# A change to a kernel

A Trainium2 kernel in raw Bass. Each change is traced through the code before it is run; then its result is given, and at the end why.

## The inputs

From the reference program:

~~~python
kernel_name = 'mk_xattn_ffn_d4_seqx_r4_a3c9ac'
~~~

The reference program's inputs, by name, type and shape:

~~~text
x: float32 [1, 2048, 256]
ctx_768: float32 [1, 1601, 192]
mask_BxS2_bf1: bool [1, 1601]
L0_xattn_Wq: float32 [256, 256]
L0_xattn_bq: float32 [256]
L0_xattn_Wkv: float32 [512, 192]
L0_xattn_bkv: float32 [512]
L0_xattn_Wo: float32 [256, 256]
L0_xattn_bo: float32 [256]
L0_ffn_gate_weight: float32 [16, 256]
L0_ffn_expert_up: float32 [16, 256, 128]
L0_ffn_expert_down: float32 [16, 128, 256]
L0_ffn_shared_up: float32 [256, 512]
L0_ffn_shared_down: float32 [512, 256]
L1_xattn_wq: float32 [256, 256]
L1_xattn_bq: float32 [256]
L1_xattn_wk: float32 [192, 256]
L1_xattn_bk: float32 [256]
L1_xattn_wv: float32 [192, 256]
L1_xattn_bv: float32 [256]
L1_xattn_wo: float32 [256, 256]
L1_xattn_bo: float32 [256]
L1_ffn_router_w: float32 [8, 256]
L1_ffn_w1: float32 [8, 1024, 256]
L1_ffn_b1: float32 [8, 1024]
L1_ffn_w2: float32 [8, 256, 1024]
L1_ffn_b2: float32 [8, 256]
L2_xattn_Wq: float32 [256, 256]
L2_xattn_bq: float32 [256]
L2_xattn_Wk: float32 [256, 192]
L2_xattn_bk: float32 [256]
L2_xattn_Wv: float32 [256, 192]
L2_xattn_bv: float32 [256]
L2_xattn_Wo: float32 [256, 256]
L2_xattn_bo: float32 [256]
L2_ffn_Wg: float32 [256, 8]
L2_ffn_bg: float32 [8]
L2_ffn_We: float32 [8, 256, 256]
L2_ffn_be: float32 [8, 256]
L3_xattn_Wq: float32 [256, 256]
L3_xattn_Wk: float32 [192, 256]
L3_xattn_Wv: float32 [192, 256]
L3_xattn_Wo: float32 [256, 256]
L3_ffn_router_w: float32 [256, 16]
L3_ffn_router_b: float32 [16]
L3_ffn_w_gate: float32 [16, 256, 352]
L3_ffn_w_up: float32 [16, 256, 352]
L3_ffn_w_down: float32 [16, 352, 256]
L3_ffn_sw_gate: float32 [256, 352]
L3_ffn_sw_up: float32 [256, 352]
L3_ffn_sw_down: float32 [352, 256]
~~~

## The kernel

This version passes the check below. Parts that the changes do not touch are left out, as marked.

~~~python
import concourse.bass as bass
from concourse import mybir
from contextlib import ExitStack
T, D, S, DC = 2048, 256, 1601, 192
P = 128
NT = T // P
Q = 512
NQ = T // Q
TPQ = Q // P
NK = (S + P - 1) // P
KREM = S - (NK - 1) * P
NG = 4
# ... lines 13 to 15 left out
CAP = 320
CT = (CAP + P - 1) // P
CLAST = CAP - (CT - 1) * P
TILES = 2 * NT + 7
PLACES = max(16 * CAP, (TILES + 1) * P)
# ... lines 21 to 23 left out
ATT = [dict(dh=16, pw=32, hpg=4, nsub=1), dict(dh=16, pw=32, hpg=4, nsub=1),
       dict(dh=32, pw=64, hpg=2, nsub=2), dict(dh=16, pw=32, hpg=4, nsub=1)]
# ... lines 26 to 30 left out
class Count:
    def __init__(self, sem, n=0):
        self.sem, self.n, self.it, self.per, self.first = sem, n, None, 0, 0
    def loop(self, it, first, per):
        self.it, self.first, self.per, self.start = it, first, per, self.n
    def end(self, trips):
        assert self.n - self.start == self.per, (self.sem, self.n - self.start, self.per)
        self.n, self.it = self.start + trips * self.per, None
    def step(self, more=1):
        self.n += more
    def at(self, back=0):
        v = self.n - back
        assert v > 0, self.sem
        return v if self.it is None or self.per == 0 else (self.it - self.first) * self.per + v
def chunk_of(n, parts):
    return [n * i // parts for i in range(parts + 1)]
def side_schedule(g, hpg, first, last):
    units = hpg * TPQ
# ... lines 49 to 54 left out
    spread = NK if nxt2 else NK - 3
    cut = chunk_of(len(jobs), spread) + [len(jobs)] * (NK - spread)
    slots = [jobs[cut[k]:cut[k + 1]] for k in range(NK)]
# ... lines 58 to 64 left out
def max_jobs(g, hpg, lo, hi):
    return [("max", g, u, c) for u in range(lo, hi) for c in range(4)]
def side_prologue(hpg):
    units = hpg * TPQ
    return max_jobs(0, hpg, 0, units) + [("turn", 0)] + max_jobs(1, hpg, 0, units * 3 // 8)
def projection_order(L, part):
    keys, values = [("key", u) for u in range(8)], [("value", v) for v in range(NK)]
    if L == 0:
        return keys[0:4] if part == 0 else [x for pair in zip(keys[4:8], values[0:4]) for x in pair] + values[4:]
    if L == 2:
        return keys if part == 0 else values
    return [x for pair in zip(keys, values[0:8]) for x in pair] + values[8:] if part == 0 else []
# ... lines 77 to 79 left out
        self.last, self.n = [None, None], 0
    def take(self, kind):
        buf, before = self.n % 2, self.last[self.n % 2]
# ... lines 83 to 85 left out
        self.last[buf] = (self.counts[kind].sem, self.counts[kind].n,
                          self.landed[kind][buf].sem, self.landed[kind][buf].n)
        return buf, before
def build(nc, A, out):
# ... lines 90 to 94 left out
    x_place = nc.dram_tensor("x_place", [PLACES, D], f32, kind="Internal").ap()
    y_place = nc.dram_tensor("y_place", [PLACES, D], f32, kind="Internal").ap()
    m_parts = nc.dram_tensor("m_parts", [4, NG * TPQ * P], bf16, kind="Internal").ap()
    ctx = ExitStack()
    with ctx:
# ... lines 100 to 108 left out
        mask_u8 = sb("mask_u8", [P, NK], u8)
        mask_col = sb("mask_col", [P, NK])
# ... lines 111 to 127 left out
        BQS = sb("bq_scaled", [P, 2])
# ... lines 129 to 137 left out
        with att:
            PR = [sb(f"probs{i}", [P, 2, Q], f32, att) for i in range(4)]
# ... lines 140 to 143 left out
            KS = sb("k_stack", [100, 16, S], bf16, att)
            V = sb("v", [P, NK, 512], f32, att)
# ... lines 146 to 155 left out
        with ln2:
            sb("skip_sums", [P, 4 * 2 * Q + 2 * Q + 16 + Q + NG * Q], f32, ln2)
            sb("skip_keys", [100, 16, S], bf16, ln2)
            sb("skip_values", [P, NK, 512], f32, ln2)
# ... lines 160 to 221 left out
        PS = ctx.enter_context(nc.psum_tensor("ps", [P, 8, 512], f32))
# ... lines 223 to 258 left out
        s_sc = sem("s_sc")
        s_pr = sem("s_pr")
        s_pv = sem("s_pv")
# ... lines 262 to 266 left out
        s_sf = sem("s_sf")
# ... lines 268 to 276 left out
        s_ctc = sem("s_ctc")
        s_by = sem("s_by")
        s_w = [sem(f"s_w{i}") for i in range(2)]
        s_h = sem("s_h")
        s_sg = sem("s_sg")
        s_hr = sem("s_hr")
        s_y = sem("s_y")
        s_yf = sem("s_yf")
        s_z = sem("s_z")
        s_ix = sem("s_ix")
        s_px = sem("s_px")
        s_xe = [sem(f"s_xe{i}") for i in range(2)]
        s_tr = sem("s_tr")
        s_te = sem("s_te")
        s_yc = sem("s_yc")
        s_yd = [sem(f"s_yd{i}") for i in range(2)]
        s_yg = [sem(f"s_yg{i}") for i in range(4)]
        s_we = [sem(f"s_we{e}") for e in range(8)]
        s_wr = sem("s_wr")
        s_ti = sem("s_ti")
        s_up = sem("s_up")
        s_uc = sem("s_uc")
        s_ut = sem("s_ut")
# ... lines 300 to 305 stand in the diff
            eng.drain().then_inc(s_fence, 1)
            eng.wait_ge(s_fence, 5 * n[0])
        def key_rows(k):
            return P if k < NK - 1 else KREM
        def load_keys(eng, L, g):
            dh, nsub, hpg = ATT[L]["dh"], ATT[L]["nsub"], ATT[L]["hpg"]
            done = s_kt[g] if L in (1, 3) else s_ks[g]
            for i, (part, _) in enumerate(PRODUCTS):
                src = k_parts[part].rearrange("(h d) s -> d h s", d=dh)[:, g * hpg:(g + 1) * hpg, :]
                r, sub = (i, 0) if nsub == 1 else (i % 3, i // 3)
                eng.dma_start(KS[r * dh:(r + 1) * dh, 4 * g + sub:4 * g + 4:nsub, :], src).then_inc(done, 16)
        @block.sync
        def _(sp):
            fences = [0]
            wpad = Count(s_wpad)
            kp, qp = Count(s_kp), Count(s_qp)
            kd, qd = [Count(s) for s in s_kd], [Count(s) for s in s_qd]
            staged = Staging({"key": Count(s_kp), "query": Count(s_qp)},
                             {"key": [Count(s) for s in s_kd], "query": [Count(s) for s in s_qd]})
            mp, md, pv = Count(s_mp), Count(s_md), Count(s_pv)
            wf = Count(s_y, Y_FREE)
            px, yc, tr = Count(s_px), Count(s_yc), Count(s_tr)
            def load_attention_weights(L):
                a = ATT[L]
                dh, pw, hpg = a["dh"], a["pw"], a["hpg"]
# ... lines 331 to 341 left out
                for j in range(hpg):
                    loads.append((WO[pw * j:pw * j + dh, :, :],
                                  A[f"wo{L}"].rearrange("(g j d) n -> j d g n", g=NG, j=hpg)[j]))
# ... lines 345 to 350 left out
            def load_constant_rows(L):
                ones_flat = const_rows[0:1, 0:S]
                rows = [(96, mask_row if L == 3 else zero_row)]
                if L in (0, 2):
                    rows += [(97, ones_flat), (98, ones_flat), (99, ones_flat)]
                for row, src in rows:
                    sp.dma_start(KS[row:row + 1, :, :], src.unsqueeze(1).to_broadcast([1, 16, S]))\
# ... lines 358 to 378 left out
            def load_queries(L, t, buf):
                a = ATT[L]
                dh, hpg = a["dh"], a["hpg"]
# ... lines 382 to 384 left out
                if a["nsub"] == 1:
                    for row, (_, part) in enumerate(PRODUCTS):
                        src = q_parts[part].rearrange("(h d) t -> d h t", d=dh)[:, g * hpg:(g + 1) * hpg, cols]
                        sp.dma_start(dst[row * dh:(row + 1) * dh, :, :], src).then_inc(s_ql[buf], 16)
                else:
                    for row, (_, part) in enumerate(PRODUCTS):
                        src = q_parts[part].rearrange("(h d) t -> d h t", d=dh)[:, g * hpg:(g + 1) * hpg, cols]
# ... lines 392 to 394 left out
            def store_max_rows(L, g):
                a = ATT[L]
                units = a["hpg"] * TPQ
# ... lines 398 to 405 left out
                sp.dma_start(QS[g][96:100, 0:4:a["nsub"], :], src).then_inc(s_mr, 16)
# ... lines 407 to 413 left out
            sp.dma_start(mask_u8[:, 0:NK - 1], A["mask"][:, 0:P * (NK - 1)].rearrange("a (k p) -> p (a k)", p=P),
                         allow_slow_non_contiguous=True).then_inc(s_mask, 16)
            sp.dma_start(mask_u8[0:KREM, NK - 1:NK], A["mask"][:, P * (NK - 1):S].rearrange("a p -> p a"),
# ... lines 417 to 431 left out
            for L in range(4):
# ... lines 433 to 452 left out
                pairs = NK * a["hpg"] // 2
                def iteration(it, first, last):
                    for g in range(NG):
                        if not (first and g == 0):
                            pv.step(pairs)
                        if not (last and g > 0):
                            if not (first and g == 0):
                                sp.wait_ge(s_pv, pv.at())
# ... lines 461 to 466 left out
                with sp.Fori(1, NQ - 1) as it:
                    for c, per in ((mp, 4), (md, 64), (pv, NG * pairs)):
                        c.loop(it, 1, per)
                    iteration(it, False, False)
                    for c in (mp, md, pv):
                        c.end(NQ - 2)
                iteration(NQ - 1, False, True)
                pv.step(pairs)
# ... lines 475 to 487 left out
                def load_expert(e, par):
                    def at(name):
                        return A[name][bass.ds(e, 1)].rearrange("a p x -> (a p) x")
# ... lines 491 to 494 left out
                    F = sum(f["ft"]) * (2 if f["gated"] else 1)
# ... lines 496 to 518 left out
                elif L == 1:
# ... lines 520 to 539 left out
                    with sp.Fori(0, TILES // 2 - 1) as i:
                        loops = ((yc, 2), (tr, 2))
                        for c, per in loops:
                            c.loop(i, 0, per)
# ... lines 544 to 546 left out
                        for c, per in loops:
# ... lines 548 to 556 left out
                else:
# ... lines 558 to 561 left out
                    def load_rows(e, par):
                        rows = x_place.rearrange("(e r) d -> e r d", r=CAP)[bass.ds(e, 1)].rearrange("a r d -> (a r) d")
                        full = (CT - 1) * P
                        sp.dma_start(XE[par][:, 0:CT - 1, :], rows[0:full, :].rearrange("(t p) d -> p t d", p=P))\
                          .then_inc(s_xe[par], 16)
                        sp.dma_start(XE[par][0:CLAST, CT - 1, :], rows[full:CAP, :]).then_inc(s_xe[par], 16)
                    def store_answers(e, par):
                        rows = y_place.rearrange("(e r) d -> e r d", r=CAP)[bass.ds(e, 1)].rearrange("a r d -> (a r) d")
                        full = (CT - 1) * P
                        sp.dma_start(rows[0:full, :].rearrange("(t p) d -> p t d", p=P), YE[par][:, 0:CT - 1, :])\
                          .then_inc(s_yd[par], 16)
                        sp.dma_start(rows[full:CAP, :], YE[par][0:CLAST, CT - 1, :]).then_inc(s_yd[par], 16)
# ... lines 574 to 582 left out
                    with sp.Fori(1, 8) as i:
                        loops = ((yc, 2 * CT), (tr, 2))
                        for c, per in loops:
                            c.loop(i, 1, per)
# ... lines 587 to 592 left out
                        for c, per in loops:
# ... lines 594 to 603 left out
        def _(pool):
# ... lines 605 to 665 left out
            for L in range(4):
# ... lines 667 to 717 left out
                if L in (1, 3):
# ... lines 719 to 751 left out
                    used = TILES * P if L == 1 else PLACES
                    for t in range(NT):
                        for r in range(2):
# ... lines 755 to 757 left out
                            pool.indirect_dma_start(yg[k % 4], None, y_place[0:used, :],
# ... lines 759 to 763 left out
        def _(act):
# ... lines 765 to 773 left out
            sc, pv, o, ot, rd, dv = Count(s_sc), Count(s_pv), Count(s_pv), Count(s_ot), Count(s_rd), Count(s_ot)
# ... lines 775 to 782 left out
            def copy_turned(chunks, bank):
                for c in chunks:
                    xt.step()
                    act.wait_ge(s_xt, xt.at())
                    for half in range(2):
                        act.activation(xnT[:, half, c * Q:(c + 1) * Q], PS[:, bank + 2 * (c % 2) + half, :],
# ... lines 789 to 820 left out
            for L in range(4):
                a = ATT[L]
                dh, pw, hpg, nsub = a["dh"], a["pw"], a["hpg"], a["nsub"]
                npair = hpg // 2
# ... lines 825 to 830 left out
                bq.step()
                act.wait_ge(s_bq, bq.at())
                for m in range(2):
                    qj.step()
                    act.wait_ge(s_qj, qj.at())
                    buf = take("query")
                    for dst in (QK[buf][:], QP[buf][:, 0, :]):
                        last = act.activation(dst, PS[:, 7 if m == 0 else 4, :], ACT.Identity,
                                              bias=BQS[:, m:m + 1], scale=scale)
                    last.then_inc(s_qc, 1)
                act.activation(warm[:], zero_col[:], ACT.Exp)
                if L == 0:
                    copy_projections(0, 1)
                for d in range(1, NQ):
                    xt.step()
                    act.wait_ge(s_xt, xt.at())
                    for half in range(2):
                        act.activation(xnT[:, half, d * Q:(d + 1) * Q], PS[:, half, :], ACT.Copy).then_inc(s_xtc, 1)
                    for m in range(2):
                        qj.step()
                        act.wait_ge(s_qj, qj.at())
                        buf, before = staged.take("query")
# ... lines 853 to 873 stand in the diff
                    if ot.n > 1:
                        act.wait_ge(s_ot, ot.at(1))
                    ot.step()
                    act.activation(OS[g % 2][:], PS[:, 4, :], ACT.Copy).then_inc(s_os, 1)
                def widen_reciprocals():
                    rd.step()
                    act.wait_ge(s_rd, rd.at())
                    if dv.n > 0:
                        act.wait_ge(s_ot, dv.at(0))
                    dv.step()
                    act.activation(RDX[:, 0:TPQ * P].rearrange("p (a w) -> p a w", w=pw),
# ... lines 885 to 890 stand in the diff
                            if k == 0 and not (first and g == 0):
                                copy_sums((g - 1) % NG)
                            if k == 3 and not (first and g == 0):
                                widen_reciprocals()
# ... lines 895 to 901 stand in the diff
                        c.end(NQ - 2)
                iteration(False)
                copy_sums(NG - 1)
                widen_reciprocals()
                act.activation(warm[:], zero_col[:], ACT.Sqrt)
                fence(act, fences)
                f = FFN[L]
                E, ft = f["E"], f["ft"]
                PB = (routing_small if L in (0, 2) else routing_large)["prob"]
                combT = combT_small if L == 2 else combT_l1
                root()
                copy_turned(range(NQ), 0)
                lc.step()
                act.wait_ge(s_lc, lc.at())
                act.activation(PB[:, :, 0:E], LG[:, :, 0:E], ACT.Sigmoid if L == 0 else ACT.Exp).then_inc(s_ex, 1)
                if L < 3:
                    copy_projections(L + 1, 0)
                if L in (1, 2):
                    for c in range(NQ):
                        ctc.step()
                        act.wait_ge(s_ct, ctc.at())
                        act.activation(combT[:, c * Q:(c + 1) * Q], PS[0:8, c % 2, :], ACT.Copy).then_inc(s_ctc, 1)
                if L == 2:
                    dn.step(4 * NT)
                elif L == 1:
                    def gelu_tile(i, par):
                        ut.step()
                        act.wait_ge(s_ut, ut.at())
                        for q in range(NF // P):
                            last = act.activation(HB[:, q * P:(q + 1) * P], PS[:, 2 + q // 4, q % 4 * P:(q % 4 + 1) * P],
                                                  ACT.Gelu, bias=BT[:, bass.ds(i, 1), q], scale=1.0)
# ... lines 933 to 942 left out
                else:
                    job = [0]
                    def expert(par):
                        for c in range(NQ):
                            for t, rows in enumerate(ft):
                                h.step()
                                act.wait_ge(s_h, h.at())
                                if f["gated"]:
# ... lines 951 to 953 left out
                                    act.activation(SG[job[0] % 2][0:rows, :], PS[0:rows, 2 * (job[0] % 2), :],
# ... lines 955 to 967 left out
                    if L < 3:
                        loops = ((h, 2 * NQ * len(ft)), (dn, 2 * NT))
                        with act.Fori(0, EA // 2) as i:
                            for c, per in loops:
                                c.loop(i, 0, per)
                            expert(0)
                            expert(1)
                            for c, per in loops:
                                c.end(EA // 2)
                        hr.step(EA * NQ * len(ft))
                    else:
                        def routed(par):
# ... lines 980 to 982 left out
                            for t, rows in enumerate(ft):
# ... lines 984 to 987 left out
                                act.activation(SG[job[0] % 2][0:rows, 0:CAP],
                                               PS[0:rows, 2 * (job[0] % 2), 0:CAP], ACT.Silu).then_inc(s_sg, 1)
                                job[0] += 1
                        loops = ((h, 2 * len(ft)), (hr, 2 * len(ft)), (tr, 2))
                        with act.Fori(0, 8) as i:
                            for c, per in loops:
                                c.loop(i, 0, per)
                            routed(0)
                            routed(1)
                            for c, per in loops:
# ... lines 998 to 1002 left out
        def _(dve):
# ... lines 1004 to 1011 left out
            os_ = Count(s_os)
# ... lines 1013 to 1016 left out
            sf, rx = Count(s_sf), Count(s_rx)
# ... lines 1018 to 1024 left out
            def masks():
                dve.wait_ge(s_mask, 3 * 16)
                link(dve.memset(mask_col[:], 0.0))
                for r, lo, hi in ((P, 0, NK - 1), (KREM, NK - 1, NK)):
                    link(dve.tensor_copy(mask_col[0:r, lo:hi], mask_u8[0:r, lo:hi]))
                    link(dve.tensor_scalar(mask_col[0:r, lo:hi], mask_col[0:r, lo:hi], 1.0, -MASKED,
# ... lines 1031 to 1074 left out
            for t in range(TPQ, NT):
                last = dve.bn_stats(stat[:, t, :], X[:, t, :])
            link(last)
            for L in range(4):
                a = ATT[L]
                dh, pw, hpg, nsub = a["dh"], a["pw"], a["hpg"], a["nsub"]
                units = hpg * TPQ
                statistics_ahead()
                normalize_chunk(0)
                for m in range(2):
                    buf, _ = staged.take("query")
                    qc.step()
                    dve.wait_ge(s_qc, qc.at())
                    split(QK[buf], QP[buf], Q, s_qp)
                for m in range(6):
                    staged.take("query")
                if L == 0:
                    masks()
                    for u in range(4):
                        staged.take("key")
                tab_ready.step()
                dve.wait_ge(s_tab, tab_ready.at())
# ... lines 1097 to 1106 stand in the diff
                        if md.n > 0:
                            dve.wait_ge(s_md, md.at())
                        md.step(16)
                    dve.wait_ge(s_sj, sj.at())
                    if job[0] == "max":
                        _, g, u, c = job
                        ins = dve.reduce_max(MX4[g % 2][:, u, c:c + 1], PS[:, bank, 0:CK[c]], AX.X)
                        ins.then_inc(s_sf, 1)
                        if u == units - 1 and c == 3:
                            dve.wait_ge(s_sf, sf.at())
                            dve.reduce_max(MX[g % 2][:, 0:units], MX4[g % 2][:, 0:units, :], AX.X).then_inc(s_mx, 1)
                    elif job[0] == "turn":
                        neg, rest = MN[0:units, :], MR[0:units, :]
                        dve.tensor_scalar(neg, PS[0:units, bank, 0:P], -1.0, None, ALU.mult).then_inc(s_sf, 1)
                        dve.wait_ge(s_sf, sf.at())
                        link(dve.tensor_copy(MP[0:units, 1, :], neg))
                        link(dve.tensor_tensor(rest, neg, MP[0:units, 1, :], ALU.subtract))
                        link(dve.tensor_copy(MP[0:units, 2, :], rest))
                        dve.tensor_tensor(MP[0:units, 3, :], rest, MP[0:units, 2, :], ALU.subtract).then_inc(s_mp, 1)
                    elif job[0] == "den":
                        g = job[1]
                        if rx.n > 0:
                            dve.wait_ge(s_rx, rx.at(0))
                        rx.step()
                        sums = PS[:, bank, :].rearrange("p (a w) -> p a w", w=pw)[:, :, dh]
                        dve.reciprocal(RD[:, 0:nd], sums).then_inc(s_sf, 1)
                        dve.wait_ge(s_sf, sf.at())
                        dve.sem_inc(s_rd, 1)
                    elif job[0] == "spread":
                        g = job[1]
                        dve.tensor_tensor(OT[:, g, :], OS[g % 2][:], PS[:, bank, :], ALU.mult).then_inc(s_sf, 1)
                        dve.wait_ge(s_sf, sf.at())
                        dve.sem_inc(s_ot, 1)
                    else:
                        t = (it - 1) * TPQ + job[1]
                        x = X[:, bass.ds(t, 1), :].rearrange("p a d -> p (a d)") if not isinstance(t, int) else X[:, t, :]
                        dve.tensor_tensor(x, x, PS[:, bank, 0:D], ALU.add).then_inc(s_sf, 1)
                def sides(jobs, it):
                    for job in jobs:
                        sf.step()
                        side(job, it)
                sides(side_prologue(hpg), 0)
                def iteration(it, first, last):
                    njob[0] = 0
                    for g in range(NG):
                        for k, slot in enumerate(side_schedule(g, hpg, first, last)):
                            sides(slot, it)
                            if last and g == NG - 1 and k < NT - TPQ:
                                if k == 0:
# ... lines 1156 to 1161 stand in the diff
                    for c, p in loops:
                        c.loop(it, 1, p)
                    iteration(it, False, False)
                    for c, p in loops:
                        c.end(NQ - 2)
                iteration(NQ - 1, False, True)
                njob[0] = 0
                sides([("den", NG - 1), ("spread", NG - 1)] + [("out", i) for i in range(TPQ)], NQ)
                dve.wait_ge(s_sf, sf.at())
                for t in range(NT - TPQ, NT):
                    last = dve.bn_stats(stat[:, t, :], X[:, t, :])
                link(last)
                fence(dve, fences)
                f = FFN[L]
                E, ft, topk = f["E"], f["ft"], f["topk"]
                rt = routing_small if L in (0, 2) else routing_large
                PB, SL, MK, RK, WI = (rt[n] for n in ("prob", "sel", "masked", "rank", "within"))
                R1, BIG, T4 = rt["r1"], rt["big"], rt.get("t4")
                normalize_tokens(L == 3)
                for u in range(8 if L < 3 else 0):
                    staged.take("key")
                gl.step({0: 6 * 16, 1: 32, 2: 16, 3: 0}[L])
# ... lines 1184 to 1241 left out
                elif L >= 2:
# ... lines 1243 to 1349 left out
                def expert(e, last=False):
                    for c in range(NQ + 1):
                        if c < NQ and f["gated"]:
                            for t, rows in enumerate(ft):
# ... lines 1354 to 1363 left out
                                dve.tensor_tensor(HT[c % 2][0:rows, t, :], SG[p][0:rows, :],
                                                  PS[0:rows, 2 * p + 1, :], ALU.mult).then_inc(s_hr, 1)
# ... lines 1366 to 1388 left out
                elif L == 1:
# ... lines 1390 to 1394 left out
                    def copy_answers(par, fresh):
                        if not fresh:
# ... lines 1397 to 1412 left out
                    with dve.Fori(1, TILES // 2 - 1) as i:
                        loops = [(up, 4), (y, 2), (yd[0], 16), (yd[1], 16), (tr, 2)]
                        for c, p in loops:
# ... lines 1416 to 1420 left out
                        for c, p in loops:
# ... lines 1422 to 1431 left out
                else:
                    EA = f["EA"]
                    if L < 3:
                        with dve.Fori(0, EA // 2 - 1) as i:
                            loops = [(y, 2 * NT), (yf, 2 * NT)]
                            for c, p in loops:
# ... lines 1438 to 1440 left out
                            for c, p in loops:
# ... lines 1442 to 1446 left out
                    else:
# ... lines 1448 to 1457 left out
                        def products(par):
                            for t, rows in enumerate(ft):
# ... lines 1460 to 1465 left out
                                dve.tensor_tensor(HT[par][0:rows, t, 0:CAP], SG[p][0:rows, 0:CAP],
                                                  PS[0:rows, 2 * p + 1, 0:CAP], ALU.mult).then_inc(s_hr, 1)
# ... lines 1468 to 1470 left out
                        with dve.Fori(1, 8) as i:
                            loops = [(y, 2 * CT), (sg, 2 * len(ft)), (h, 2 * len(ft)), (yd[0], 32), (yd[1], 32)]
                            for c, p in loops:
# ... lines 1474 to 1477 left out
                            for c, p in loops:
# ... lines 1479 to 1483 left out
        def _(pe):
            fences = [0]
            mm = pe.matmul
            xn, xtc, wa, wk = Count(s_xn), Count(s_xtc), Count(s_wa), Count(s_wk)
            kc, vc, qc, qe, xp = Count(s_kc), Count(s_vc), Count(s_qc), Count(s_qe), Count(s_xp)
            ksc, ql, mr = Count(s_ksc), [Count(s) for s in s_ql], Count(s_mr)
            ks_queues = [[Count(s) for s in s_ks], [Count(s) for s in s_kt]]
            pr, use, cs, rx, os_, ot, sf, mx = Count(s_pr), Count(s_pr), Count(s_os), Count(s_rx), Count(s_os), Count(s_ot), Count(s_sf), Count(s_mx)
# ... lines 1492 to 1496 left out
            def turn_chunk(bank, tile):
# ... lines 1498 to 1500 left out
                for half in range(2):
                    for i in range(TPQ):
                        last = pe.transpose(PS[:, bank + half, i * P:(i + 1) * P],
# ... lines 1504 to 1516 left out
            def project_key(u, fresh):
                m, c = u // 4, u % 4
                n = min(Q, S - c * Q)
                if not fresh:
# ... lines 1521 to 1523 left out
                mm(o, WK0[:, cols], C0[:, c * Q:c * Q + n], start=True, stop=False)
                mm(o, WK1[:, cols], C1[:, c * Q:c * Q + n], start=False, stop=True).then_inc(s_kj, 1)
            def project_value(v, fresh):
                if v == 0:
                    pe.wait_ge(s_wa, wa.at())
                if not fresh:
# ... lines 1530 to 1533 left out
                mm(o, C0[:, ks_], WV0[:], start=True, stop=False)
                mm(o, C1[:, ks_], WV1[:], start=False, stop=True).then_inc(s_vj, 1)
            def project_next(L, part):
                if part == 0:
                    wk.step(16 * (3 if L < 3 else 2))
                    hpg = ATT[L]["hpg"]
                    wa.step(16 * (6 + hpg if L < 3 else 3 + hpg))
# ... lines 1541 to 1545 left out
                        project_value(n, n < 2)
            for L in range(4):
                a = ATT[L]
                dh, pw, hpg, nsub = a["dh"], a["pw"], a["hpg"], a["nsub"]
                npair, units = hpg // 2, hpg * TPQ
                if L == 0:
                    pe.wait_ge(s_ctx, 2 * 16)
                    project_next(0, 0)
                turn_chunk(5, lambda i: XNC[:, i, :])
                def project_query(bank, c, m):
                    cols = slice(m * P, (m + 1) * P)
                    mm(PS[:, bank, :], WQ[:, 0, cols], xnT[:, 0, c * Q:(c + 1) * Q], start=True, stop=False)
                    return mm(PS[:, bank, :], WQ[:, 1, cols], xnT[:, 1, c * Q:(c + 1) * Q], start=False, stop=True)
                pe.wait_ge(s_wa, wa.at())
                pe.wait_ge(s_xtc, xtc.at())
                for m in range(2):
                    qc.step()
                    project_query(7 if m == 0 else 4, 0, m).then_inc(s_qj, 1)
                pe.wait_ge(s_qc, qc.at())
                ksc.step({0: 4 * 16, 1: 16, 2: 4 * 16, 3: 16}[L])
                pe.wait_ge(s_ksc, ksc.at())
                ks = ks_queues[L % 2]
                for g in range(NG):
# ... lines 1569 to 1580 stand in the diff
                        if u == 0 and c == 0:
                            pe.wait_ge(s_ql[g], ql[g].at())
                            pe.wait_ge(ks[g].sem, ks[g].at())
                    elif job[0] == "turn":
                        mx.step()
                        pe.wait_ge(s_mx, mx.at())
                    elif job[0] == "den":
                        os_.step()
                        pe.wait_ge(s_os, os_.at())
                    elif job[0] == "spread":
                        rx.step()
                        pe.wait_ge(s_rx, rx.at())
                    elif job[0] == "out" and job[1] == 0:
                        if ot.n > 0:
                            pe.wait_ge(s_ot, ot.at())
                    if njob[0] == 1:
# ... lines 1597 to 1604 stand in the diff
                        j, qt = u // TPQ, u % TPQ
                        last = mm(PS[:, bank, 0:CK[c]], QS[g][0:97, slot_of(j), qt * P:(qt + 1) * P],
                                  KS[0:97, (g * hpg + j) * nsub, CKO[c]:CKO[c] + CK[c]], start=True, stop=True)
                    elif job[0] == "turn":
                        last = pe.transpose(PS[0:units, bank, 0:P], MX[job[1] % 2][:, 0:units], ident[:])
                    elif job[0] == "den":
                        for i in range(TPQ):
                            last = pe.transpose(PS[:, bank, i * P:(i + 1) * P], OS[job[1] % 2][:, i * P:(i + 1) * P], ident[:])
                    elif job[0] == "spread":
                        for i in range(TPQ):
                            last = pe.transpose(PS[:, bank, i * P:(i + 1) * P], RDX[:, i * P:(i + 1) * P], ident[:])
                        ot.step()
                    else:
                        i = job[1]
                        for g in range(NG):
                            last = mm(PS[:, bank, 0:D], OT[:, g, i * P:(i + 1) * P], WO[:, g, :],
                                      start=g == 0, stop=g == NG - 1)
# ... lines 1622 to 1644 stand in the diff
                            last = mm(PS[pw * jj:pw * jj + pw, 4, :],
                                      V[0:r, k, (g * hpg + jj) * pw:(g * hpg + jj) * pw + pw],
                                      PR[used[0] % 4][0:r, i, :], start=k == 0, stop=k == NK - 1,
                                      skip_group_check=True)
                        used[0] += 1
                        last.then_inc(s_pv, 1)
                def turn_ahead(d):
                    if d == 1 and L == 0:
                        pe.wait_ge(s_kc, kc.at())
                    xp.step()
                    pe.wait_ge(s_xp, xp.at())
                    for half in range(2):
                        for i in range(TPQ):
                            last = pe.transpose(PS[:, half, i * P:(i + 1) * P], XNC[:, i, half * P:(half + 1) * P], ident[:])
                    last.then_inc(s_xt, 1)
                    xtc.step(2)
                def query_ahead(d, m):
                    if m == 0:
                        pe.wait_ge(s_xtc, xtc.at())
                        if d == 1 and L == 0:
                            pe.wait_ge(s_vc, vc.at())
                    if d > 1:
                        pe.wait_ge(s_qe, qe.at(1))
                    qe.step()
                    project_query(2 + m, d, m).then_inc(s_qj, 1)
                behind = projection_order(0, 1) if L == 0 else []
                for d in range(1, NQ):
                    behind += [("turn", d), ("query", (d, 0)), ("query", (d, 1))]
                for n, job in enumerate(side_prologue(hpg)):
                    side(job)
                    if n % 3 == 2 and behind:
                        kind, u = behind.pop(0)
                        if kind == "key":
                            project_key(u, False)
                        elif kind == "value":
                            project_value(u, u < 2)
                        elif kind == "turn":
                            turn_ahead(u)
                        else:
                            query_ahead(*u)
# ... lines 1685 to 1691 stand in the diff
                        mr.step(16)
                        pe.wait_ge(s_mr, mr.at())
                        for k, slot in enumerate(side_schedule(g, hpg, first, last)):
                            for job in slot[:2]:
                                side(job)
                            cut = [2 + n for n in chunk_of(max(len(slot) - 2, 0), 2 * npair)]
                            for j in range(npair):
                                for i in range(2):
                                    scores(g, k, j, i)
                                    for job in slot[cut[2 * j + i]:cut[2 * j + i + 1]]:
                                        side(job)
                            if k == 0 and not (first and g == 0):
                                weigh((g - 1) % NG, NK - 1)
                            elif k > 0:
                                if k == 1 and not (first and g == 0):
                                    cs.step()
# ... lines 1708 to 1716 stand in the diff
                    iteration(False, False)
                    for c, p in loops:
                        c.end(NQ - 2)
                iteration(False, True)
                weigh(NG - 1, NK - 1)
                njob[0] = 0
                for job in [("den", NG - 1), ("spread", NG - 1)] + [("out", i) for i in range(TPQ)]:
                    side(job)
                cs.step()
                fence(pe, fences)
                f = FFN[L]
                E, ft = f["E"], f["ft"]
                gl.step({0: 6 * 16, 1: 32, 2: 16, 3: 0}[L])
                combT = combT_small if L == 2 else combT_l1
                WUF, WDF, HTF = (WUS, WDS, HTS) if L == 0 else (WU, WD, HT)
                if L == 0:
                    pe.wait_ge(s_gl, gl.at())
                def logits(c):
                    for t in range(c * TPQ, (c + 1) * TPQ):
                        for k in range(2):
                            last = mm(PS[:, 4, t * E:(t + 1) * E], xnT[:, k, t * P:(t + 1) * P], GW[:, L, k, 0:E],
                                      start=k == 0, stop=k == 1)
# ... lines 1739 to 1749 left out
                if L in (1, 3):
                    sl, n = routing_large["sel"][:, :, 0:E], NT * E
                    mm(PS[:, 1, 0:n].rearrange("p (t e) -> p t e", e=E), tri[:], sl, start=True, stop=True)
                    mm(PS[:, 2, 0:n].rearrange("p (t e) -> p t e", e=E), ones[:], sl, start=True, stop=True)\
# ... lines 1754 to 1756 left out
                if L in (1, 2):
# ... lines 1758 to 1765 left out
                    for t in range(NT):
# ... lines 1767 to 1769 left out
                        mm(PS[:, 4 + t % 4, 0:D], combT[:, t * P:(t + 1) * P], B2[:], start=True, stop=True).then_inc(s_by, 1)
                hj, yj = [0], [0]
                def expert(par):
                    F = sum(ft)
# ... lines 1774 to 1777 left out
                    for c in range(NQ + 1):
                        if c < NQ:
                            at = 0
                            for t, rows in enumerate(ft):
                                if f["gated"]:
                                    if hr.n > 1:
                                        pe.wait_ge(s_hr, hr.at(1))
                                    banks = [(2 * (hj[0] % 2), 0), (2 * (hj[0] % 2) + 1, F)]
                                else:
                                    if hr.n > 3:
                                        pe.wait_ge(s_hr, hr.at(3))
                                    banks = [(hj[0] % 4, 0)]
                                hr.step()
                                hj[0] += 1
                                for b, off in banks:
                                    for k in range(2):
                                        last = mm(PS[0:rows, b, :], up[:, k, off + at:off + at + rows],
                                                  xnT[:, k, c * Q:(c + 1) * Q], start=k == 0, stop=k == 1)
                                at += rows
                                last.then_inc(s_h, 1)
                        if c >= 1:
# ... lines 1799 to 1801 left out
                            for i in range(TPQ):
# ... lines 1803 to 1807 left out
                                for t, rows in enumerate(ft):
                                    last = mm(PS[:, b, 0:D], HTF[(c - 1) % 2][0:rows, t, i * P:(i + 1) * P],
                                              WDF[par][0:rows, t, :], start=t == 0, stop=t == len(ft) - 1)
                                last.then_inc(s_y, 1)
                if L == 2:
                    pe.wait_ge(s_yf, yf.at())
                    with pe.Fori(0, 2) as i:
                        loops = [(yf, 64), (w[0], 16), (w[1], 16)]
                        for c, p in loops:
                            c.loop(i, 0, p)
                        for par in range(2):
                            w[par].step(16)
                            pe.wait_ge(s_w[par], w[par].at())
                            for t in range(NT):
# ... lines 1822 to 1824 left out
                                for k in range(2):
                                    last = mm(PS[:, t % 8, :], xnT[:, k, t * P:(t + 1) * P],
                                              WUS[par][:, k * 512:(k + 1) * 512], start=k == 0, stop=k == 1)
                                last.then_inc(s_y, 1)
                        for c, p in loops:
                            c.end(2)
                elif L == 1:
# ... lines 1832 to 1839 left out
                    def project(e, par, ahead=1):
# ... lines 1841 to 1845 left out
                        for half in range(2):
                            for k in range(2):
                                w1 = WA[:, bass.ds(e, 1), k * NF + half * 512:k * NF + (half + 1) * 512]
                                last = mm(PS[:, half, :], XT1[par][:, k * P:(k + 1) * P],
# ... lines 1850 to 1862 left out
                    def answer(e, par):
                        pe.wait_ge(s_ge, ge.at())
                        for q in range(NF // P):
                            w2 = WA[:, bass.ds(e, 1), 2 * NF + q * D:2 * NF + (q + 1) * D]
                            last = mm(PS[:, 4 + par, 0:D], HB[:, q * P:(q + 1) * P],
# ... lines 1868 to 1877 left out
                    with pe.Fori(1, TILES // 2) as i:
                        loops = [(xe[0], 16), (xe[1], 16), (te, 2), (uc, 4), (ge, 2)]
                        for c, p in loops:
# ... lines 1881 to 1887 left out
                        for c, p in loops:
# ... lines 1889 to 1901 left out
                else:
                    EA = f["EA"]
                    nw = {0: 32, 3: 48}[L]
                    if L < 3:
                        with pe.Fori(0, EA // 2) as i:
                            loops = [(hr, 2 * NQ * len(ft)), (yf, 2 * NT), (w[0], nw), (w[1], nw)]
                            for c, p in loops:
# ... lines 1909 to 1911 left out
                            for c, p in loops:
                                c.end(EA // 2)
                    else:
# ... lines 1915 to 1928 left out
                        def hidden(par):
                            F = sum(ft)
# ... lines 1931 to 1935 left out
                            for t, rows in enumerate(ft):
# ... lines 1937 to 1940 left out
                                for v in range(2):
                                    for k in range(2):
                                        last = mm(PS[0:rows, b + v, 0:CAP], up[:, k, v * F + at:v * F + at + rows],
                                                  XT[par][:, k, :], start=k == 0, stop=k == 1)
                                at += rows
                                last.then_inc(s_h, 1)
                        def answer(par):
                            pe.wait_ge(s_hr, hr.at())
                            for t in range(CT):
# ... lines 1950 to 1953 left out
                                for q, rows in enumerate(ft):
                                    last = mm(PS[0:r, 4 + t % 2, 0:D], HT[par][0:rows, q, t * P:t * P + r],
                                              WD[1 - par][0:rows, q, :], start=q == 0, stop=q == len(ft) - 1)
# ... lines 1957 to 1962 left out
                        with pe.Fori(1, 8) as i:
                            loops = [(hr, 2 * len(ft)), (w[0], nw), (w[1], nw), (xe[0], 32), (xe[1], 32),
                                     (te, 2), (yc, 2 * CT)]
                            for c, p in loops:
# ... lines 1967 to 1971 left out
                            for c, p in loops:
# ... lines 1973 to 2026 left out
~~~

## The check

Each version is built for the chip and then run in the instruction-level simulator with its race detector on. The run must end, and the outputs must be finite and agree with the reference within bounds. A version can fail by a data race, a semaphore race, a deadlock, NaN or inf, wrong values, a read of memory that it has not written, or a refusal by the build. The simulator fills memory that was never written with NaN and refuses most reads of bytes that still belong to an earlier tile.

## Change 1, to the kernel above

~~~diff
--- before.py
+++ after.py
@@ -300,6 +300,7 @@
         s_ge = sem("s_ge")
         s_out = sem("s_out")
         HR_FREE, YF_FREE, Y_FREE = 4, 4, 2 * TPQ
+        SIDE_BANKS = [5, 6, 7, 3]
         block = ctx.enter_context(nc.Block())
         def fence(eng, n):
             n[0] += 1
@@ -853,21 +854,20 @@
                         act.wait_ge(before[0], before[1])
                         act.activation(QK[buf][:], PS[:, 2 + m, :], ACT.Identity, bias=BQS[:, m:m + 1],
                                        scale=scale).then_inc(s_qe, 1)
-                pair = [0]
+                head = [0]
                 def exps(k):
                     r = key_rows(k)
-                    bias = mask_col if L == 3 else None
-                    for j in range(npair):
-                        b = pair[0] % 2
+                    for j in range(hpg):
                         sc.step()
                         act.wait_ge(s_sc, sc.at())
-                        if pv.n > 3:
-                            act.wait_ge(s_pv, pv.at(3))
-                        pv.step()
-                        act.activation(PR[pair[0] % 4][0:r, :, :], PS[0:r, 2 * b:2 * b + 2, :], ACT.Exp,
+                        if j % 2 == 0:
+                            if pv.n > 3:
+                                act.wait_ge(s_pv, pv.at(3))
+                            pv.step()
+                        act.activation(PR[head[0] // 2 % 4][0:r, j % 2, :], PS[0:r, head[0] % 3, :], ACT.Exp,
                                        bias=mask_col[0:r, k:k + 1] if L == 3 else zero_col[0:r, :],
                                        scale=1.0).then_inc(s_pr, 1)
-                        pair[0] += 1
+                        head[0] += 1
                 def copy_sums(g):
                     o.step(NK * npair)
                     act.wait_ge(s_pv, o.at())
@@ -885,6 +885,7 @@
                                    RD[:, 0:TPQ * hpg].unsqueeze(2).to_broadcast([P, TPQ * hpg, pw]),
                                    ACT.Copy).then_inc(s_rx, 1)
                 def iteration(first):
+                    head[0] = 0
                     for g in range(NG):
                         for k in range(NK):
                             exps(k)
@@ -895,7 +896,7 @@
                 iteration(True)
                 with act.Fori(1, NQ - 1) as it:
                     n = NG * NK * npair
-                    for c, per in ((sc, n), (pv, n), (o, n), (ot, NG), (rd, NG), (dv, NG)):
+                    for c, per in ((sc, 2 * n), (pv, n), (o, n), (ot, NG), (rd, NG), (dv, NG)):
                         c.loop(it, 1, per)
                     iteration(False)
                     for c in (sc, pv, o, ot, rd, dv):
@@ -1097,10 +1098,10 @@
                 bq.step()
                 dve.wait_ge(s_bq, bq.at())
                 scale = 0.25 if dh == 16 else 32.0 ** -0.5
-                njob = [0]
+                njob, banks = [0], [3]
                 nd = TPQ * hpg
                 def side(job, it):
-                    bank = 5 + njob[0] % 3
+                    bank = SIDE_BANKS[njob[0] % banks[0]]
                     njob[0] += 1
                     sj.step()
                     if job[0] == "turn":
@@ -1156,6 +1157,7 @@
                                     dve.wait_ge(s_sf, sf.at())
                                 dve.bn_stats(stat[:, k, :], X[:, k, :])
                 per = sum(len(s) for g in range(NG) for s in side_schedule(g, hpg, False, False))
+                banks[0] = 4
                 iteration(0, True, False)
                 with dve.Fori(1, NQ - 1) as it:
                     loops = ((sj, per), (sf, per), (md, 64), (v, 4 * 3), (rx, NG))
@@ -1569,12 +1571,12 @@
                     ks_queues[L % 2][g].step(6 * 16)
                 for q in range(3):
                     ql[q].step(7 * 16)
-                njob, pair, used = [0], [0], [0]
+                njob, banks, head, used = [0], [3], [0], [0]
                 def slot_of(j):
                     return j * nsub
                 def side(job):
-                    bank = 5 + njob[0] % 3
-                    fresh = njob[0] < 3
+                    bank = SIDE_BANKS[njob[0] % banks[0]]
+                    fresh = njob[0] < banks[0]
                     njob[0] += 1
                     if job[0] == "max":
                         _, g, u, c = job
@@ -1597,8 +1599,7 @@
                         if sf.n > 0:
                             pe.wait_ge(s_sf, sf.at(0))
                     elif not fresh:
-                        if sf.n > 2:
-                            pe.wait_ge(s_sf, sf.at(2))
+                        pe.wait_ge(s_sf, sf.at(banks[0] - 1))
                     sf.step()
                     if job[0] == "max":
                         _, g, u, c = job
@@ -1622,23 +1623,24 @@
                     last.then_inc(s_sj, 1)
                 def scores(g, k, j, i):
                     r = key_rows(k)
-                    b = 2 * (pair[0] % 2)
-                    if i == 0:
-                        if pr.n > 1:
-                            pe.wait_ge(s_pr, pr.at(1))
-                        pr.step()
+                    b = head[0] % 3
+                    head[0] += 1
+                    if head[0] == 1:
+                        if pr.n > 0:
+                            pe.wait_ge(s_pr, pr.at())
+                    elif pr.n > 2:
+                        pe.wait_ge(s_pr, pr.at(2))
+                    pr.step()
                     jj = 2 * j + i
                     for sub in range(nsub):
                         rows = 100 if sub == 0 else 96
-                        last = mm(PS[0:r, b + i, :], KS[0:rows, (g * hpg + jj) * nsub + sub, k * P:k * P + r],
+                        last = mm(PS[0:r, b, :], KS[0:rows, (g * hpg + jj) * nsub + sub, k * P:k * P + r],
                                   QS[g][0:rows, slot_of(jj) + sub, :], start=sub == 0, stop=sub == nsub - 1)
-                    if i == 1:
-                        pair[0] += 1
-                        last.then_inc(s_sc, 1)
+                    last.then_inc(s_sc, 1)
                 def weigh(g, k):
                     r = key_rows(k)
                     for j in range(npair):
-                        use.step()
+                        use.step(2)
                         pe.wait_ge(s_pr, use.at())
                         for i in range(2):
                             jj = 2 * j + i
@@ -1685,7 +1687,7 @@
                 assert not behind
                 pe.wait_ge(s_qe, qe.at())
                 def iteration(first, last):
-                    njob[0] = 0
+                    njob[0] = head[0] = 0
                     for g in range(NG):
                         if not (last and g > 0):
                             ql[(g + 3) % 4].step(7 * 16)
@@ -1708,9 +1710,10 @@
                                     pe.wait_ge(s_os, cs.at())
                                 weigh(g, k - 1)
                 njobs = sum(len(s) for g in range(NG) for s in side_schedule(g, hpg, False, False))
+                banks[0] = 4
                 iteration(True, False)
                 with pe.Fori(1, NQ - 1) as it:
-                    loops = [(mr, 64), (pr, NG * NK * npair), (use, NG * NK * npair), (cs, NG), (os_, NG), (ot, NG), (rx, NG),
+                    loops = [(mr, 64), (pr, NG * NK * hpg), (use, NG * NK * hpg), (cs, NG), (os_, NG), (ot, NG), (rx, NG),
                              (sf, njobs), (mx, NG)] + [(c, 7 * 16) for c in ql]
                     for c, p in loops:
                         c.loop(it, 1, p)
~~~

### Trace

1. Hunks in diff order.
 - `SIDE_BANKS = [5, 6, 7, 3]` is a new Python list.
 - ACT `exps`: one activation per head instead of per pair. It touches banks `head[0] % 3`, `PR[head[0] // 2 % 4][.., j % 2, ..]`, s_sc, s_pv, s_pr.
 - ACT `iteration`: `head[0] = 0`; the loop count of sc becomes `2 * n`.
 - DVE `side`: bank from `SIDE_BANKS[njob[0] % banks[0]]`, with `banks` 3, then 4 before `iteration(0, ...)`.
 - PE `side`: the same bank rule, `fresh` below `banks[0]`, wait `sf.at(banks[0] - 1)`.
 - PE `scores`: bank `head[0] % 3`, wait and increment per head.
 - PE `weigh`: `use.step(2)`.
 - PE `iteration`: head reset, `banks[0] = 4`, pr and use per trip become `NG * NK * hpg`.

2. Constants: NK = 13, KREM = 1601 - 1536 = 65, NG = 4, NQ = 4, TPQ = 4. For hpg = 4 a query chunk has 4·13·4 = 208 heads and 104 pairs; for hpg = 2 it has 104 heads and 52 pairs.

3. Do PE and ACT name the same score bank? PE resets `head` and calls `scores(g, k, j, i)` in the order jj = 2j + i, taking `b = head[0] % 3` before the increment. ACT resets `head` and runs `for j in range(hpg)` for each k, incrementing at the end. Head 0 is bank 0, head 1 bank 1, head 3 bank 0, head 207 bank 0 on both sides. 208 % 3 = 1, so rotation would not carry across a `Fori` back edge, but both reset at the top of the body. The banks agree.

4. Can PE overwrite a bank ACT still reads? In the steady part `pe.wait_ge(s_pr, pr.at(2))` precedes `pr.step()`. With N scores counted it waits for N - 2, which covers exp N - 3, the previous user of the same bank. Head 3 of the first chunk waits for 1, exp 0. Heads 1 and 2 at L = 0 need nothing. At a new chunk the rotation jumps: head 207 used bank 0 and new head 0 uses bank 0. There `head[0] == 1` holds after the increment, and `pr.at()` waits for every earlier exp. Heads 1 and 2 then find free banks. This closes it, also for the last chunk.

5. Who used banks 0 to 3 before the first scores? `turn_ahead` writes 0 and 1, and `query_ahead` writes 2 and 3, read by ACT. The wait on `xtc.at()` in `query_ahead(d, 0)` and `pe.wait_ge(s_qe, qe.at())` after the prologue cover all ACT reads. The latter also covers bank 3 for its new user, the side jobs. Prologue side jobs run with `banks` at 3, hence only 5, 6, 7, while query work owns bank 3.

6. Does ACT read a score too early or write PR too early? `last.then_inc(s_sc, 1)` is now per head, after the last `sub`, and `sc.step()` is per head, so each exp waits for its own score. For even j, pair p waits for `pv.at(3)` = p - 3, thus pair p - 4 weighed, the last reader of PR[p % 4]. For odd j the same pair is already covered on the same queue. hpg is even, so j % 2 equals head % 2.

7. Does the head reset break the PR rotation? PE's `used[0]` is not reset per chunk. 104 % 4 = 0 and 52 % 4 = 0, so pair 0 of a new chunk falls on PR[0] either way. PE's lag of npair leaves `used` at 104 - npair when the loop body is traced, and a trip adds 104, again 0 mod 4. The slots agree on every trip.

8. `weigh`: `use.step(2)` makes pair p wait for s_pr ≥ 2(p + 1), both halves done. The first pair waits for 2. PE reads `PR[used[0] % 4][0:r, i, :]` and ACT writes half j % 2. Rows 0:65 at k = 12 are written and read alike.

9. Loop assertions in `Count.end`: pr steps once per score, 4·13·hpg. use takes 2·npair for each of NG·NK weigh calls in the middle body, the same number. ACT sc steps 4·13·hpg = 2n, while pv remains n and o is NG·NK·npair = n. All match. Scope of `banks`: `expert` on PE assigns its own local `banks`, so the list survives and is recreated per L.

10. Side bank reuse: job N in a chunk uses the bank of job N - 4. `sf.at(3)` before `sf.step()` gives total - 3, which covers job total - 4. The first four jobs are fresh: the first takes the `njob[0] == 1` branch and waits for all earlier s_sf, so jobs 1 to 3 (banks 6, 7, 3) are free. In the prologue, `sf.at(2)` at job 3 is at least 1, so the dropped guard cannot trip `assert v > 0`. In the tail (den, spread, four out) both engines reset `njob` with `banks` at 4; job 4 uses bank 5 and waits for job 0. DVE's s_sf increment is attached to the instruction reading the bank in every kind.

11. Bank conflicts: the Trainium skill's PSUM page says two engines on one bank and quadrant collide. ACT reads 0 to 2 and 4, DVE reads 5, 6, 7, 3, and PE enters each only after the waits above. Bank 4 keeps the `copy_sums` and `cs` protocol. The following FFN use of 0 to 3 starts after `fence`.

12. Does the tighter score wait close a cycle? For k = 1, hpg = 4, the fourth score (head 7) now needs exp 4, which follows `copy_sums` on ACT. That needs the previous group's weigh, issued at k = 0, and s_ot two copies back; neither depends on k = 1 scores. Exps at k need pair 2k - 3 weighed; before scores(k) PE has weighed through pair 2k - 3. That closes. The wait for all exps at a chunk start needs only weighs already issued.

13. `widen_reciprocals` follows exps(3) and needs s_rd from "den". For k = 4, head 19 needs exp 16, behind that widening. A den job late in slot 4 would therefore cycle; its placement is in lines 58 to 64, left out. PE's "spread" must wait for s_rx, itself behind den; a den in slots 1 to 3 is compatible with everything printed. The printed lines show no cycle.

14. Weighing: waits, counts and banks agree at first, middle and last trips. The riskiest new access is a side job writing bank 3 just after query work, closed by `pe.wait_ge(s_qe, qe.at())`; the chunk restart on bank 0 is closed by `pr.at()`. A small doubt remains over the unseen den slot. The forecast is a pass.

Verdict before the run: it passes the check (chance of passing: 88 in 100).

### Result

The version passed the check. It also gave the right result on a Trainium2 chip.

## Why change 1 passed

A near version failed with a data race:

~~~text
PsumBankConflict: PSUM bank conflict (core 0): PE WRITE(ps) and the earlier Activation READ(ps) both use PSUM bank 1, partitions 0-31, and nothing orders them: the earlier instruction is Activation instruction #481 and engine PE is only synchronized with Activation instructions through #479.
Prior Instruction I-4682 : ACT Activation wait:S[s_sc]>=R[Activation_tmp_4679] out=[dt.float32@probs3_set+512:[[1024, 65], [1, 512]]] in=[dt.float32@ps_set+512:[[4096, 65], [1, 512]], dt.float32@zero_col_set:[[1, 65], [1, 1]], 1, 0] func=ActivationFunctionType.Exp  update:S[s_pr]++1
[cut]
~~~

From that version to this one:

~~~diff
--- before.py
+++ after.py
@@ -886,4 +886,5 @@
                                    ACT.Copy).then_inc(s_rx, 1)
                 def iteration(first):
+                    head[0] = 0
                     for g in range(NG):
                         for k in range(NK):
@@ -1625,5 +1626,8 @@
                     b = head[0] % 3
                     head[0] += 1
-                    if pr.n > 2:
+                    if head[0] == 1:
+                        if pr.n > 0:
+                            pe.wait_ge(s_pr, pr.at())
+                    elif pr.n > 2:
                         pe.wait_ge(s_pr, pr.at(2))
                     pr.step()
@@ -1684,5 +1688,5 @@
                 pe.wait_ge(s_qe, qe.at())
                 def iteration(first, last):
-                    njob[0] = 0
+                    njob[0] = head[0] = 0
                     for g in range(NG):
                         if not (last and g > 0):
~~~

The easiest place to break is the `Fori` back edge. A body is traced once, and with hpg = 4 it holds 4·13·4 = 208 scores; 208 % 3 = 1, so a running `head` does not continue its rotation into the next trip.

In the near version the middle body is traced with heads 208 to 415. It starts on bank 208 % 3 = 1 and ends on 415 % 3 = 1. The next trip's first score writes bank 1 while `pr.at(2)` leaves the last two exps unwaited.

The message matches: bank 1, Activation #481 against synchronization through #479, two short. The earlier reader writes `probs3` at +512 with 65 rows: half 1 of pair 207 (207 % 4 = 3) at the last key tile, so the body's last exp. The PE instruction is not printed; it is likely the next trip's first score.

Here both engines set `head[0] = 0` per chunk, and `if head[0] == 1` waits for `pr.at()`, every earlier exp. Head 207 and new head 0 both use bank 0, so the full wait is needed; `pr.at(2)` is right again afterwards. The rule, that two engines on one bank and quadrant must be ordered, comes from the skill's PSUM page and the message.

The trace in hindsight. Steps 3 and 4 decided it: step 3 saw 208 % 3 = 1 and the reset on both engines, and step 4 closed the restart on bank 0 by the full wait, which is the very protection the near version lacked. Step 14 ranks the bank 3 handover as riskiest and the chunk restart second; the near run shows that the restart is where a close variant broke. Step 13 rested on left-out lines 58 to 64 for where the "den" job sits. The pass settles that no cycle arises in the simulator, and the chip run also ended with the right result.

To carry over. When a buffer rotation is changed inside a loop body traced once, check that the uses per trip divide by the number of buffers; if not, check that the first use of each trip waits for every earlier reader and that both engines restart the rotation together.
